# A change to a kernel

A Trainium2 kernel in raw Bass. Each change is traced through the code before it is run; then its result is given, and at the end why.

## The inputs

From the reference program:

~~~python
kernel_name = 'mk_gnn_preln_d2_gnn_r8_1206c7'
~~~

The reference program's inputs, by name, type and shape:

~~~text
x: float32 [12500, 256]
src: int32 [200000]
dst: int32 [200000]
edge_attr_16: float32 [200000, 16]
edge_attr_4: float32 [200000, 4]
L0_gnn_W_up0: float32 [64, 64]
L0_gnn_W_up1: float32 [64, 64]
L0_gnn_M1: float32 [16, 64]
L0_gnn_M2: float32 [64, 64]
L0_gnn_M3: float32 [64, 64]
L0_gnn_M4: float32 [64, 256]
L0_gnn_W_lin0: float32 [64, 64]
L0_gnn_W_lin1: float32 [64, 64]
L0_gnn_Wsc0: float32 [64, 64]
L0_gnn_Wsc1: float32 [64, 64]
L0_gnn_Wc0: float32 [64, 5]
L0_gnn_Wc1: float32 [64, 4]
L0_gnn_WB0: float32 [64, 64]
L0_gnn_WB1: float32 [64, 64]
L0_gnn_gamma0: float32 [64]
L0_gnn_beta0: float32 [64]
L0_gnn_gamma1: float32 [64]
L1_gnn_W1: float32 [256, 256]
L1_gnn_al1: float32 [4, 64]
L1_gnn_ar1: float32 [4, 64]
L1_gnn_b1: float32 [256]
L1_gnn_W2: float32 [256, 256]
L1_gnn_al2: float32 [4, 64]
L1_gnn_ar2: float32 [4, 64]
L1_gnn_b2: float32 [256]
~~~

## The kernel

This version passes the check below. Parts that the changes do not touch are left out, as marked.

~~~python
from contextlib import ExitStack
import numpy as np
import concourse.bass as bass
from concourse import mybir
F32, I32, BF16 = mybir.dt.float32, mybir.dt.int32, mybir.dt.bfloat16
ALU, ACT = mybir.AluOpType, mybir.ActivationFunctionType
X = mybir.AxisListType.X
P = 128
N, E, C, H, HID, R = 12500, 200000, 64, 4, 64, 16
D = 4 * C
NT = -(-N // P)
NP_ = NT * P
NPAIR = NT // 2
NQUAD = -(-NT // 4)
VALID = N - (NT - 1) * P
HALF = 4 * P
SBT = 32
SB = -(-E // (SBT * P))
T = SB * SBT
EP = T * P
TG = 14
TP = T // TG
CH = EP // P
# ... lines 24 to 30 stand in the diff
SPARE = 4
BIG = 1.0e30
SKIP = float(1 << 22)
EPS = 1e-5
assert FILLED > 0 and 0 < LAST <= SBT and EC <= EP and NT % 2 == 0 and T == TG * TP and EP == P * CH and T % 8 == 0 and SB % 2 == 1
class Signal:
    def __init__(self, sem, per=1, inc=1, ahead=0):
        self.sem, self.per, self.inc, self.base = sem, per, inc, ahead * per * inc
    def at(self, i, k=None, back=0):
        k = (self.per if k is None else k) - back * self.per
        return i * (self.per * self.inc) + (self.base + k * self.inc)
class Count:
    def __init__(self, sem):
        self.sem, self.n = sem, 0
# ... lines 45 to 48 left out
def bc(ap, dim, shape):
    return ap.unsqueeze(dim).to_broadcast(shape)
def col(ap, n):
    return bass.IndirectOffsetOnAxis(ap=ap[:, n:n + 1], axis=0)
# ... lines 53 to 58 left out
def program(nc, a, out):
    q = Shared()
    q.a, q.out, q.sems = a, out, []
    top = ExitStack()
    with top:
# ... lines 64 to 67 left out
        def sb(ctx, name, shape, dt=F32):
            return ctx.enter_context(nc.sbuf_tensor(unique(name), shape, dt))
        def pb(ctx, name, shape, dt=F32):
            return ctx.enter_context(nc.psum_tensor(unique(name), shape, dt))
        def sem(name):
            q.sems.append(nc.alloc_semaphore(name=unique(name)))
            return q.sems[-1]
        def dram(name, shape, dt=F32):
            return nc.dram_tensor(name, shape, dt, kind="Internal").ap()
        q.sb, q.pb, q.sem = sb, pb, sem
# ... lines 78 to 88 left out
        q.behind_d = dram("behind", (1 + P * P,))
        q.iota_f = sb(top, "iota_f", [P, P])
        q.ident = sb(top, "ident", [P, P])
        q.seg_add, q.seg_back, q.seg_mul = (sb(top, "seg_" + n, [P, SB * H * (SBT + 1)], BF16) for n in ("add", "back", "mul"))
        q.samep = sb(top, "samep", [P, CH])
        q.chunk_node, q.chunk_at, q.chunk_head, q.chunk_fix = (sb(top, "chunk_" + n, [P, 1], I32) for n in ("node", "at", "head", "fix"))
        q.chunk_link = sb(top, "chunk_link", [P, H])
        q.chunk_whole = sb(top, "chunk_whole", [H, P])
        q.head_idx = sb(top, "head_idx", [TP, TG], I32)
        q.fix_idx = sb(top, "fix_idx", [TP, TG], I32)
        q.row_idx = sb(top, "row_idx", [P, P], I32)
        q.first_idx = sb(top, "first_idx", [P, P], I32)
        q.unit = sb(top, "unit", [P, 2 * H])
        q.eps_c = sb(top, "eps_c", [P, 1])
        q.stat = sb(top, "stat", [P, 4])
        q.wl = sb(top, "wl", [P, 2, C])
        q.wbd, q.wsd = (sb(top, n, [P, 2, P]) for n in ("wbd", "wsd"))
        q.wc, q.gmm = sb(top, "wc", [P, 9]), sb(top, "gmm", [P, 3])
# ... lines 107 to 130 left out
def head(nc, q):
    a, sb, pb = q.a, q.sb, q.pb
    line = a["dst_line"]
    B, XB, EB = 3, 5, 4
    LAG = 6
    with ExitStack() as c:
        ii = sb(c, "ii", [P, P], I32)
        d, dp = sb(c, "d", [TP, TG, P], I32), sb(c, "dp", [TP, TG, 2], I32)
        same, pos, lp = (sb(c, n, [TP, TG, P]) for n in ("same", "pos", "lp"))
# ... lines 140 to 154 left out
        ps = [pb(c, f"ps_s{k}", [P, 4, P]) for k in range(2)]
        hist, pre = pb(c, "hist", [P, P]), pb(c, "pre", [P, 1])
        pT = [pb(c, f"pT{b}", [P, 2, 2 * P]) for b in range(2)]
        pU = [pb(c, f"pU{b}", [P, 2, D]) for b in range(2)]
# ... lines 159 to 168 left out
        own = Count(q.sem("hd_pool"))
        made = {"lay": []}
        lay = [(src, dst, g0) for src, dst in ((lp, q.lastpos), (same, q.whole)) for g0 in range(0, TG, 4)]
# ... lines 172 to 174 left out
        with nc.Block(no_gpsimd_drain=True) as block:
            @block.vector
            def _(eng):
                def flags():
                    n = dv.up(eng.memset(same[:, :, P - 1:P], 0.0))
                    eng.wait_ge(s_d, 32)
                    n = dv.up(eng.tensor_tensor(same[:, :, 0:P - 1], d[:, :, 0:P - 1], d[:, :, 1:P], ALU.is_equal))
# ... lines 182 to 190 left out
                    made["pos"] = dv.up(eng.tensor_scalar(pos[:, :, :], same[:, :, :], -1.0, 1.0, ALU.mult, ALU.add))
                    eng.wait_ge(dv.sem, k)
                    for j, v in enumerate((hi, lo)):
                        made["oh"] = dv.up(eng.tensor_tensor(oh[:, j, :, :], bc(v[:, :], 2, [TP, TG, P]),
                                                             bc(q.iota_f[:TP, :], 1, [TP, TG, P]), ALU.is_equal))
                    eng.wait_ge(dv.sem, made["pos"])
                    n = dv.up(eng.tensor_tensor(pos[:, :, :], pos[:, :, :], bc(q.iota_f[:TP, :], 1, [TP, TG, P]), ALU.mult))
                    eng.wait_ge(dv.sem, n)
                    made["lp"] = dv.up(eng.tensor_tensor_scan(flat(lp), flat(same), flat(pos), 0.0, ALU.mult, ALU.add))
                def counts():
# ... lines 201 to 210 left out
                    made["whole"] = dv.up(eng.tensor_copy(same[:, :, :], bc(wh[:, :], 2, [TP, TG, P])))
# ... lines 212 to 251 left out
                def before(i):
                    here = slice(2 * i, 2 * i + 2)
# ... lines 254 to 258 left out
                    n = dv.up(eng.tensor_tensor(le[:, i % 2, :, :], ends[i % EB][:, :, :], bc(q.node_id[:, here], 2, [P, 2, P]), ALU.is_le))
# ... lines 260 to 272 left out
                for i in range(NPAIR):
# ... lines 274 to 282 left out
                    for j in range(compared(i - 1), compared(i)):
                        before(j)
                eng.wait_ge(dv.sem, made["lay"][-1])
            @block.gpsimd
            def _(eng):
                eng.iota(ii[:, :], pattern=[[1, P]], base=0, channel_multiplier=0).then_inc(s_io, 1)
                n = own.up(eng.memset(q.ident[:, :], 0.0))
                eng.wait_ge(own.sem, n)
                eng.affine_select(out=q.ident[:, :], in_=q.ident[:, :], compare_op=ALU.not_equal, fill=1.0, base=0,
                                  pattern=[[-1, P]], channel_multiplier=1).then_inc(s_id, 1)
                n = own.up(eng.memset(q.upper[:, :], 1.0))
                eng.wait_ge(own.sem, n)
                eng.affine_select(out=q.upper[:, :], in_=q.upper[:, :], compare_op=ALU.is_gt, fill=0.0, base=0,
                                  pattern=[[1, P]], channel_multiplier=-1).then_inc(s_up, 1)
                eng.iota(fi_i[:, :], pattern=[[TP * P, TG]], base=0, channel_multiplier=P).then_inc(s_fi, 1)
                eng.iota(q.chunk_at[:, :], pattern=[[1, 1]], base=-1, channel_multiplier=CE)
                eng.iota(q.node_id[:, :], pattern=[[P, P]], base=0, channel_multiplier=1).then_inc(s_nid, 1)
# ... lines 300 to 302 left out
                for i in range(NPAIR):
                    if i >= EB:
                        eng.wait_ge(s_le, i - EB + 1)
                    for k in range(2):
                        eng.indirect_dma_start(out=ends[i % EB][:, k, :], out_offset=None, in_=a["dst_rows"],
                                               in_offset=col(q.cut_idx, 2 * i + k)).then_inc(s_end[i % EB], 16)
# ... lines 309 to 346 left out
            def _(eng):
# ... lines 348 to 358 left out
                def laid(n):
                    src, dst, g0 = lay[n]
                    eng.wait_ge(dv.sem, max(made["lp"] if src is lp else made["whole"], made["lay"][n - 2] if n > 1 else 0))
# ... lines 362 to 391 left out
            def _(eng):
# ... lines 393 to 397 left out
                for i in range(NPAIR + 1):
# ... lines 399 to 408 left out
                    if i > 0:
# ... lines 410 to 413 left out
                        eng.activation(up[p % B][:, :, :], pU[p % 2][:, :, :], ACT.Copy).then_inc(s_row, 1)
def layer0_edges(nc, q):
    a, sb, pb = q.a, q.sb, q.pb
    B = 4
    K = 2 * B
    BOTH = 3
    with ExitStack() as c:
# ... lines 421 to 423 left out
        at = sb(c, "at", [4 * R, 2, HALF])
        sh = sb(c, "sh", [P, B, 8, 4])
        gb = sb(c, "gb", [P, B, 8, 5, C])
# ... lines 427 to 439 left out
        s_at = [Signal(q.sem(f"at{m}"), inc=16, ahead=1) for m in range(2)]
        s_sh = [Signal(q.sem(f"sh{g}"), inc=16) for g in range(B)]
        s_g = [Signal(q.sem(f"g{k}"), per=4, inc=16) for k in range(K)]
        s_mm = Signal(q.sem("mm"), per=6)
        s_si = Signal(q.sem("si"), per=6)
        s_mm.base = s_si.base = 4
        s_pt = Signal(q.sem("pt"), per=K)
        s_ts = Signal(q.sem("ts"), per=K)
        s_sq = Signal(q.sem("sq"), per=K)
        s_sel = Signal(q.sem("sel"), per=K, ahead=1)
        s_use = Signal(q.sem("use"), per=K, ahead=1)
        s_msg = Signal(q.sem("msg"), per=K, ahead=1)
        s_sum = Signal(q.sem("sum"), per=K, ahead=1)
        s_ev = Signal(q.sem("ev"), per=K, ahead=1)
        s_st = [Signal(q.sem(f"st{k}"), per=2, inc=16, ahead=1) for k in range(4)]
        dv = Signal(q.sem("dv"), per=4 * K, ahead=1)
# ... lines 456 to 466 left out
        with nc.Block() as block:
            @block.sync
            def _(eng):
                for s in s_st:
                    eng.sem_inc(s.sem, s.base)
# ... lines 472 to 475 left out
                def body(i, last):
                    for k in range(1, K + 1):
                        eng.wait_ge(s_ev.sem, s_ev.at(i, k - 1))
                        eng.nop(nofuse=True)
                        eng.dma_start(out_v[i * K + (k - 1), :, :, :], ost[:, (k - 1) % 4, :, :]).then_inc(s_st[(k - 1) % 4].sem, 16)
                        if k in (4, 8) and not last:
                            eng.wait_ge(s_mm.sem, s_mm.at(i, radial[k]))
                            eng.nop(nofuse=True)
                            features(i + 2, k // 4 - 1)
                        if k % 2 == 0 and not last:
                            eng.wait_ge(s_msg.sem, s_msg.at(i, k))
                            eng.nop(nofuse=True)
                            harmonics(i + 1, group(k))
# ... lines 489 to 499 left out
                for m, done in ((0, 1), (1, 4)):
                    eng.wait_ge(s_mm.sem, done)
                    features(1, m)
                over(eng, body)
                eng.wait_ge(s_ev.sem, s_ev.at(SB - 1, K))
                eng.dma_start(out_v[SB * K, :, :, :], ost[:, K % 4, :, :]).then_inc(s_st[K % 4].sem, 16)
                eng.wait_ge(s_st[0].sem, s_st[0].at(SB - 1) + 16)
                for s in s_st[1:]:
                    eng.wait_ge(s.sem, s.at(SB - 1))
                for m in range(2):
                    eng.wait_ge(s_at[m].sem, 16 * (SB + 1))
            @block.gpsimd
            def _(eng):
                def body(i, last):
                    for k in range(1, K + 1):
                        eng.wait_ge(s_use.sem, s_use.at(i, k, back=1))
                        eng.nop(nofuse=True)
                        for j in range(filled(last, k)):
                            eng.indirect_dma_start(out=gb[:, group(k), half(k) + j, 0:4, :].rearrange("p a c -> p (a c)"), out_offset=None,
                                                   in_=q.table0[:, :],
                                                   in_offset=bass.IndirectOffsetOnAxis(ap=q.src[:, (i * K + k - 1) * 4 + j:(i * K + k - 1) * 4 + j + 1], axis=0)).then_inc(s_g[k - 1].sem, 16)
# ... lines 521 to 523 left out
            def _(eng):
                eng.sem_inc(s_sum.sem, s_sum.base - 1)
# ... lines 526 to 539 left out
                def sums(i, k):
# ... lines 541 to 547 left out
                    ins.then_inc(s_sum.sem, 1)
# ... lines 549 to 558 left out
                def body(i, last):
                    for k in range(1, K + 1):
                        if not (last and k == K):
                            eng.wait_ge(s_use.sem, s_use.at(i, k - 1))
                            if k in (4, 8):
                                eng.wait_ge(s_si.sem, s_si.at(i, radial[k] - 1))
                            eng.nop(nofuse=True)
                            paths(k + 1)
                        sums(i, k - 1)
                        if k in radial and not (last and k > 2):
                            eng.wait_ge(s_si.sem, s_si.at(i, radial[k] - 1))
                            if k in (4, 8):
                                m = k // 4 - 1
                                eng.wait_ge(s_at[m].sem, s_at[m].at(i, 1))
                                eng.nop(nofuse=True)
                                first_layer(m)
                            else:
                                eng.nop(nofuse=True)
                                next_layer((k - 1) % 4)
# ... lines 578 to 580 left out
            def _(eng):
                eng.sem_inc(s_ev.sem, s_ev.base - 1)
                eng.sem_inc(s_sel.sem, s_sel.base)
# ... lines 584 to 591 left out
                def choose(i, k):
                    eng.wait_ge(s_sq.sem, s_sq.at(i, k))
                    eng.wait_ge(s_sum.sem, s_sum.at(i, k - 4))
# ... lines 595 to 601 left out
                def evac(i, k):
                    eng.wait_ge(s_sum.sem, s_sum.at(i, k))
                    eng.wait_ge(s_st[k % 4].sem, s_st[k % 4].at(i, k // 4))
                    eng.activation(ost[:, k % 4, :, :], po[:, :, :], ACT.Copy).then_inc(s_ev.sem, 1)
# ... lines 606 to 612 left out
                def body(i, last):
                    for k in range(1, K + 1):
                        if not (last and k == K):
                            if k % 2 == 0:
                                eng.wait_ge(s_sh[group(k + 1)].sem, s_sh[group(k + 1)].at(i + k // K))
                            scaled(i, k + 1)
                        choose(i, k)
                        if not (last and k == K):
                            squares(i, k + 1)
                        evac(i, k - 1)
                        if k in radial and not (last and k > 2):
                            eng.wait_ge(s_mm.sem, s_mm.at(i, radial[k]))
                            silu({0: r[0][:, :, :], 1: r[1][:, :, :], 2: r3[:, 1 - pair(k), :, :]}[k % 4])
# ... lines 626 to 628 left out
            def _(eng):
                eng.sem_inc(s_use.sem, s_use.base - 1)
                eng.memset(m1[:, :], 0.0)
                eng.memset(m23[:, :, :], 0.0).then_inc(s_wz, 1)
                eng.sem_inc(dv.sem, dv.base - 3)
# ... lines 634 to 637 left out
                eng.sem_inc(s_msg.sem, s_msg.base - 1)
                eng.wait_ge(s_w, 160)
                eng.tensor_scalar(m4[:, 3 * C:D], m4[:, 3 * C:D], float(np.float32(1.0) / np.sqrt(np.float32(3.0))), None, ALU.mult).then_inc(s_m4, 1)
# ... lines 641 to 646 left out
                def dot_products(i, k, last):
                    rows, factors = tiles(k)
                    n = filled(last, k)
                    if n > 0:
                        eng.wait_ge(s_g[k - 1].sem, s_g[k - 1].at(i, n))
# ... lines 652 to 659 left out
                def body(i, last):
                    for k in range(1, K + 1):
                        b, n = k % 4, 4 * (k - 1)
                        ahead = not (last and k == K)
                        j, up = (k + 1, 0) if k < K else (1, 1)
                        rows, factors = tiles(k)
                        x0, x1 = rows[:, :, 0, :], rows[:, :, 1:4, :]
                        s1 = bc(factors[:, :, 1:4], 3, [P, 4, 3, C])
                        w = pt[k % 2][:, :, :].rearrange("p t (a c) -> p t a c", c=C)
                        both = parts[:, b:b + 5:4, :, 0, :].rearrange("p s t c -> p t s c")
                        eng.wait_ge(s_ts.sem, s_ts.at(i, k))
                        eng.tensor_tensor(w[:, :, 1, :], x0, w[:, :, 1, :], ALU.mult).then_inc(dv.sem, 1)
                        total(i, k - 1)
                        eng.wait_ge(s_sum.sem, s_sum.at(i, k - 4))
                        eng.wait_ge(dv.sem, dv.at(i, n + 1))
                        eng.tensor_tensor(msg[:, b, :, 1:4, :], bc(w[:, :, 1, :], 2, [P, 4, 3, C]), s1, ALU.mult)
                        if ahead:
                            dot_products(i + up, j, last).then_inc(dv.sem, 1)
                        eng.tensor_tensor(tmp[:, b, :, 1:4, :], x1, bc(w[:, :, 2, :], 2, [P, 4, 3, C]), ALU.mult)
                        if ahead:
                            eng.wait_ge(dv.sem, dv.at(i, n + 2))
                            dot_first(j).then_inc(dv.sem, 1)
                        eng.wait_ge(dv.sem, dv.at(i, n))
                        eng.tensor_tensor(both, rows[:, :, 0::4, :], w[:, :, 0::3, :], ALU.mult).then_inc(s_use.sem, 1)
                        if ahead:
                            eng.wait_ge(dv.sem, dv.at(i, n + 3))
                            dot_second(j).then_inc(dv.sem, 1)
# ... lines 687 to 693 left out
def stitch(nc, q):
    a, sb, pb = q.a, q.sb, q.pb
    CK, W = T // 4, SBT + 1
    with ExitStack() as c:
# ... lines 698 to 704 left out
        first, base, after = (sb(c, n, [P, 1]) for n in ("first", "base", "after"))
# ... lines 706 to 722 left out
        with nc.Block(no_gpsimd_drain=True) as block:
# ... lines 724 to 745 left out
            def _(eng):
# ... lines 747 to 749 left out
                def segments(n):
                    if n == 0:
# ... lines 752 to 758 left out
                        eng.tensor_tensor(q.samep[:, 0:CE], c0[:, :], c1[:, :], ALU.is_equal).then_inc(s_seg, 1)
# ... lines 760 to 766 left out
                    elif n == 4:
                        eng.tensor_copy(base[:, :], q.chunk_at[:, :])
                        eng.tensor_scalar(after[:, :], q.samep[:, 0:1], -SKIP, SKIP, ALU.mult, ALU.add)
                        eng.tensor_tensor_scan(lead[:, 1:], q.samep[:, 1:CE], q.samep[:, 1:CE], 1.0, ALU.mult, ALU.mult).then_inc(s_seg, 1)
                    elif n == 5:
                        eng.wait_ge(s_seg, 2)
                        eng.tensor_tensor(q.chunk_link[:, :], q.samep[:, 0:1].to_broadcast([P, H]), lead[:, CE - 1:CE].to_broadcast([P, H]), ALU.mult)
                        eng.tensor_reduce(first[:, :], lead[:, :], X, ALU.add).then_inc(s_seg, 1)
# ... lines 775 to 808 left out
                def carried(x, j):
                    ts = slice(x * CK, (x + 1) * CK)
# ... lines 811 to 814 left out
                    first = 0.0 if x == 0 else cb[:, j, x * CK:x * CK + 1]
# ... lines 816 to 819 left out
                def joined(x, gs):
                    src = ps[(len(pairs) + x) % 2][:TP, :, :]
                    rows = hd[:, gs[0]:gs[-1] + 1, 0:D]
# ... lines 823 to 825 left out
                    eng.tensor_tensor(rows, rows, src.rearrange("p (g j) c -> p g (j c)", j=2), ALU.add).then_inc(s_fin, 1)
# ... lines 827 to 840 left out
            def _(eng):
# ... lines 842 to 851 left out
                def back(x, gs):
# ... lines 853 to 870 left out
            def _(eng):
                def tails_across(x, gs):
                    eng.wait_ge(s_in, x + 1)
                    eng.activation(tT[:, :, across(gs)].rearrange("p j (g t) -> p g j t", t=TP),
                                   ps[x % 2][:, :, 0:TP].rearrange("p (g j) t -> p g j t", j=2), ACT.Copy).then_inc(s_tev, 1)
# ... lines 876 to 882 left out
            def _(eng):
                for g in range(TG):
                    eng.indirect_dma_start(out=hd[:, g, :], out_offset=None, in_=q.sums0_x, element_offset=q.spare,
                                           in_offset=col(q.head_idx, g)).then_inc(s_hd, 16)
# ... lines 887 to 892 left out
def chunk_stitch(nc, q, name):
    sb, pb = q.sb, q.pb
    with ExitStack() as c:
# ... lines 896 to 905 left out
        s_tl, s_hd, s_fix, s_max, s_cm, s_cmT, s_fac, s_exp, s_row, s_dif = (
            q.sem(f"{name}_{n}") for n in ("tl", "hd", "fix", "max", "cm", "cmT", "fac", "exp", "row", "dif"))
# ... lines 908 to 912 left out
        with nc.Block(no_gpsimd_drain=True) as block:
# ... lines 914 to 917 left out
            def _(eng):
                eng.indirect_dma_start(out=hd[:, :], out_offset=None, in_=q.sums1_x, in_offset=col(q.chunk_head, 0)).then_inc(s_hd, 16)
# ... lines 920 to 924 left out
            def _(eng):
# ... lines 926 to 948 left out
                eng.tensor_tensor(by_head(tl[:, 0:D]), by_head(tl[:, 0:D]), bc(rows4[:, AL, :], 2, [P, H, C]), ALU.mult).then_inc(s_tl2, 1)
# ... lines 950 to 991 left out
            def _(eng):
# ... lines 993 to 999 left out
                eng.activation(tT[:, :, :], pt[:, D:2 * D].rearrange("p (j e) -> p j e", j=2), ACT.Copy).then_inc(s_tev, 1)
def tiles_of(g):
    return range(4 * g, min(4 * g + 4, NT))
def layer0_update(nc, q):
    a, sb, pb = q.a, q.sb, q.pb
    RB = 3
    with ExitStack() as c:
# ... lines 1007 to 1009 left out
        rows = q.x
# ... lines 1011 to 1023 left out
        s_row, s_hs = ([q.sem(f"up_{n}{b}") for b in range(RB)] for n in ("row", "hs"))
# ... lines 1025 to 1030 left out
        with nc.Block() as block:
            @block.sync
            def _(eng):
                def load(g):
                    w = width(g)
                    for k in range(2):
                        n0 = 4 * g * P + k * w
                        for h in range(2):
                            eng.dma_start(hs[g % RB][half(k), h::2, 0:w], q.hT_d[half(h), :, n0:n0 + w]).then_inc(s_hs[g % RB], 16)
# ... lines 1040 to 1056 left out
            def _(eng):
                for g in range(NQUAD):
                    if g >= RB:
                        eng.wait_ge(s_pG, g - RB + 1)
                    for x, t in enumerate(tiles_of(g)):
                        eng.indirect_dma_start(out=rows[g % RB][:, x, :], out_offset=None, in_=q.sums0_x, element_offset=q.spare,
                                               in_offset=col(q.row_idx, t)).then_inc(s_row[g % RB], 16)
            @block.vector
            def _(eng):
# ... lines 1066 to 1103 left out
                def scores(k):
# ... lines 1105 to 1108 left out
                    for j, y in enumerate((pp, rr)):
                        eng.tensor_reduce(q.we[:, j, D + k * H:D + (k + 1) * H], y[:, :].rearrange("p (h c) -> p h c", c=C), X, ALU.add).then_inc(s_we, 1)
# ... lines 1111 to 1178 left out
            def _(eng):
                def across(g):
# ... lines 1181 to 1184 left out
                    eng.activation(gT[g % 2][:, :, 0:n], pG[:, :, 0:n], ACT.Copy).then_inc(s_gT, 1)
# ... lines 1186 to 1192 left out
                def results(g):
# ... lines 1194 to 1202 left out
                    eng.activation(q.oT[:, g, :, 0:w], pO[:, :, 0:w], ACT.Copy).then_inc(s_o, 1)
# ... lines 1204 to 1213 left out
def layer0_norm_and_gat_nodes(nc, q):
    a, sb, pb = q.a, q.sb, q.pb
    B = 3
    with ExitStack() as c:
# ... lines 1218 to 1235 left out
        with nc.Block(no_gpsimd_drain=True) as block:
# ... lines 1237 to 1268 left out
            def _(eng):
# ... lines 1270 to 1295 left out
                def results(g):
# ... lines 1297 to 1303 left out
                    eng.tensor_tensor(f[g % 2][:, 0:m, :], pF[:, 0:m, 0:GR], bc(bias[:, :], 1, [P, m, GR]), ALU.add).then_inc(s_f, 1)
# ... lines 1305 to 1310 left out
            def _(eng):
                def back(g):
# ... lines 1313 to 1335 left out
                for g in range(NQUAD + 2):
                    if g < NQUAD:
                        back(g)
# ... lines 1339 to 1343 left out
            def _(eng):
                def normed(g):
# ... lines 1346 to 1348 left out
                    eng.activation(o[:, 1:4, :], o[:, 1:4, :], ACT.Copy, scale=q.stat[:, 2:3]).then_inc(s_n, 1)
# ... lines 1350 to 1366 left out
def gat_output(nc, q, n):
    a, sb, pb = q.a, q.sb, q.pb
    B, F = 4, 3
    with ExitStack() as c:
        rows = [sb(c, f"rows{b}", [P, 4, GR]) for b in range(B)]
        v = [sb(c, f"v{b}", [P, 4, D]) for b in range(B)]
        XB = n
        ex = [pb(c, f"ex{b}", [P, 4, D]) for b in range(XB)]
# ... lines 1375 to 1379 left out
        moved = lambda g, m: 16 * sum(size(y) for y in range(g % m, g + 1, m))
        times = lambda g, m: g // m + 1
        if n == 1:
# ... lines 1383 to 1388 left out
            pZ = pb(c, "pZ", [P, 2, 4 * P])
            pF = pb(c, "pF", [P, 4, 512])
            s_w, s_we, s_pZ, s_h, s_pF, s_f = (q.sem(f"o{n}_" + y) for y in ("w", "we", "pZ", "h", "pF", "f"))
            s_tab, s_sc = ([q.sem(f"o{n}_{y}{b}") for b in range(F)] for y in ("tab", "sc"))
        else:
            rd = pb(c, "rd", [P, 2, 4, H])
            x1 = [sb(c, f"x1{b}", [P, 4, D]) for b in range(B)]
            s_x1, s_out = ([q.sem(f"o{n}_{y}{b}") for b in range(B)] for y in ("x1", "out"))
        with nc.Block(no_gpsimd_drain=n == 1) as block:
            @block.sync
            def _(eng):
                if n == 1:
                    eng.dma_start(bias[:, 0:D], a["L1_gnn_b2"].partition_broadcast(P)).then_inc(s_w, 16)
                    eng.dma_start(we[:, :, 0:D], a["L1_gnn_W2"].rearrange("(j p) c -> p j c", p=P)).then_inc(s_w, 16)
                    for k, y in enumerate(("al", "ar")):
# ... lines 1404 to 1421 left out
            def _(eng):
                def gather(g):
                    if g >= B:
                        eng.wait_ge(s_v, g - B + 1)
                    for i, t in enumerate(tiles_of(g)):
                        eng.indirect_dma_start(out=rows[g % B][:, i, :], out_offset=None, in_=q.sums1_x,
                                               in_offset=col(q.row_idx, t)).then_inc(s_row[g % B], 16)
                def scatter(g):
                    eng.wait_ge(s_f, g + 1)
                    for i, t in enumerate(tiles_of(g)):
                        eng.indirect_dma_start(out=q.er_start, out_offset=col(q.first_idx, t), in_=f[g % F][:, i, FR:GR],
# ... lines 1433 to 1446 left out
            def _(eng):
                def scaled(g):
                    m, r, o = size(g), rows[g % B], v[g % B]
# ... lines 1450 to 1459 left out
                    eng.tensor_tensor(o[:, 0:m, :].rearrange("p t (h c) -> p t h c", c=C), r[:, 0:m, 0:D].rearrange("p t (h c) -> p t h c", c=C),
                                      bc(w, 3, [P, m, H, C]), ALU.mult).then_inc(s_v, 1)
                def elu(g):
# ... lines 1463 to 1466 left out
                    else:
# ... lines 1468 to 1470 left out
                        eng.tensor_tensor(o[:, 0:m, 0:C], e[:, 0:m, 0:C], x1[g % B][:, 0:m, 0:C], ALU.add)
                        u, y = (z[:, 0:m, C:D].rearrange("p t (c x) -> p t c x", x=3) for z in (o, e))
                        eng.tensor_tensor(u, y, x1[g % B][:, 0:m, C:D].rearrange("p t (x c) -> p t c x", c=C), ALU.add).then_inc(s_u, 1)
                if n == 1:
                    eng.memset(bias[:, D:], 0.0)
                    eng.wait_ge(s_w, 64)
                    for k in range(2):
                        m = dv.up(eng.tensor_tensor(wt[:, :, :], we[:, :, 0:D], bc(alr[:, k, :], 1, [P, 2, D]), ALU.mult))
                        eng.wait_ge(dv.sem, m)
                        eng.tensor_reduce(we[:, :, D + k * H:D + (k + 1) * H],
                                          wt[:, :, :].rearrange("p j (h c) -> p j h c", c=C), X, ALU.add).then_inc(s_we, 1)
                        eng.wait_ge(s_we, k + 1)
                def results(g):
# ... lines 1484 to 1488 left out
                    eng.tensor_tensor(f[g % F][:, 0:m, :], pF[:, 0:m, 0:GR], bc(bias[:, :], 1, [P, m, GR]), ALU.add).then_inc(s_f, 1)
# ... lines 1490 to 1498 left out
            def _(eng):
# ... lines 1500 to 1507 left out
                def across(g):
# ... lines 1509 to 1512 left out
                    eng.activation(hT[g % 2][:, :, 0:m], pZ[:, :, 0:m], ACT.Copy).then_inc(s_h, 1)
# ... lines 1514 to 1518 left out
            if n == 1:
                @block.tensor
                def _(eng):
# ... lines 1522 to 1529 left out
                    def features(g):
                        eng.wait_ge(s_h, g + 1)
                        if g > 0:
                            eng.wait_ge(s_f, g)
                        for i in range(size(g)):
                            for j in range(2):
                                ins = eng.matmul(pF[:, i, 0:GR], hT[g % 2][:, j, i * P:(i + 1) * P], we[:, j, :], start=j == 0, stop=j == 1)
                        ins.then_inc(s_pF, 1)
                    eng.wait_ge(s_we, 2)
                    for g in range(NQUAD + 1):
                        if g > 0:
                            features(g - 1)
                        if g < NQUAD:
# ... lines 1543 to 1549 stand in the diff
    with ExitStack() as c:
        held = sb(c, f"held{n}", [P, H, CE])
        ini = sb(c, f"ini{n}", [P, H])
        ix = sb(c, f"ix_g{n}", [P, CE], I32)
        gb = sb(c, f"gb_g{n}", [P, B, SBT, GR])
# ... lines 1555 to 1564 stand in the diff
        s_g = [Signal(q.sem(nm(f"g{p}")), per=SBT, inc=16) for p in range(B)]
        s_ge = [q.sem(nm(f"ge{x}")) for x in range(len(ENDS))]
        s_d = Signal(q.sem(nm("d")))
# ... lines 1568 to 1581 stand in the diff
        with nc.Block(no_gpsimd_drain=True) as block:
            @block.sync
            def _(eng):
                def body(s, p):
                    eng.wait_ge(s_seg.sem, s_seg.at(s))
                    eng.wait_ge(s_sum.sem, s_sum.at(s))
# ... lines 1588 to 1595 stand in the diff
                for x, ts in enumerate((slice(0, SBT), slice(SBT, CE))):
                    eng.dma_start(ix[:, ts], a["src_chunks"][:, ts]).then_inc(s_ix[x], 16)
                eng.dma_start(ch, q.er_start[0:EC, :].rearrange("(p e) h -> p (e h)", p=P)).then_inc(s_ch, 16)
                eng.dma_start(q.sums1_x[EC:, 0:D], a[f"L1_gnn_b{n}"].unsqueeze(0).to_broadcast([EP + 1 - EC, D])).then_inc(s_none, 16)
                eng.dma_start(q.sums1_x[EC:EP, D:GR].rearrange("(p r) c -> p r c", p=P), bc(q.unit[:, :], 1, [P, (EP - EC) // P, GR - D])).then_inc(s_none, 16)
                eng.dma_start(q.sums1_x[EP:, D:GR], q.unit[0:1, :]).then_inc(s_none, 16)
                for s in range(SB - 2):
                    body(s, s % B)
                for x, e in enumerate(ENDS):
                    end(x, *e)
                for p in range(B):
                    eng.wait_ge(s_st[p].sem, s_st[p].base + 16 * (sum(1 for s in range(SB - 2) if s % B == p)
                                                                 + sum(len(stores(x, t0, t1)) for x, (s, t0, t1) in enumerate(ENDS) if s % B == p)))
                eng.wait_ge(s_none, 48)
            @block.gpsimd
            def _(eng):
                def rows(s, j, p, signal):
                    eng.indirect_dma_start(out=gb[:, p, j, 0:FR], out_offset=None, in_=q.table1[:, :],
                                           in_offset=bass.IndirectOffsetOnAxis(ap=ix[:, s * SBT + j:s * SBT + j + 1], axis=0)).then_inc(signal, 16)
                def free(s, i, p):
                    if p == B - 1:
                        eng.wait_ge(s_held, H * SPANS)
# ... lines 1618 to 1624 stand in the diff
                    for j in range(SBT):
                        rows(s, j, s % B, s_g[s % B].sem)
                for x, (s, t0, t1) in enumerate(ENDS):
                    if t0 == 0:
                        free(s, s // B, s % B)
                    for j in range(t0, t1):
# ... lines 1631 to 1637 stand in the diff
                    eng.wait_ge(s_den.sem, s_den.at(s))
# ... lines 1639 to 1655 stand in the diff
                        nonlocal made
                        made += 1
                        ins.then_inc(s_dv, 1)
                        return made
                    def after(k):
                        eng.wait_ge(s_dv, k)
                    rows = gb[:, p, :, :]
                    here = bass.ds(first, m)
                    add_m, back_m, mul_m = masks
# ... lines 1665 to 1671 stand in the diff
                    eng.wait_ge(s_seg.sem, s_seg.at(s, back=1))
                    eng.tensor_copy(lead(ee), carry(mm_))
                    eng.wait_ge(*arrived)
                    k_el = own(eng.tensor_tensor(x, rows[:, t0:t1, D:FR].rearrange("p t h -> p h t"), held[:, :, here], ALU.add))
                    after(k_el)
                    k_el = own(eng.scalar_tensor_tensor(x, x, 0.2, x, ALU.mult, ALU.max))
                    after(k_el)
                    k_fs = own(eng.tensor_tensor_scan(line(fs, m), add_m, line(ee, m), -BIG, ALU.add, ALU.max))
                    after(k_fs)
                    k_mm = own(eng.tensor_tensor_scan(line(mm_, m)[:, ::-1], back_m, line(fs, m)[:, ::-1], -BIG, ALU.add, ALU.max))
# ... lines 1682 to 1713 stand in the diff
                    m = t1 - t0
                    add, back, mul = (y[:, :].rearrange("p (h t) -> p h t", h=H) for y in masks)
                    flags = q.samep[:, s * SBT + t0:s * SBT + t1]
                    eng.memset(add[:, :, 0:1], -BIG).then_inc(s_mask, 1)
                    eng.memset(back[:, :, 0:1], -BIG).then_inc(s_mask, 1)
                    eng.memset(mul[:, :, 0:1], 0.0).then_inc(s_mask, 1)
                    eng.tensor_copy(mul[:, :, 1:], bc(flags, 1, [P, H, m])).then_inc(s_mask, 1)
                    eng.tensor_scalar(add[:, :, 1:], bc(flags, 1, [P, H, m]), BIG, -BIG, ALU.mult, ALU.add).then_inc(s_mask, 1)
                    eng.tensor_scalar(back[:, :, 1:], bc(flags[:, ::-1], 1, [P, H, m]), BIG, -BIG, ALU.mult, ALU.add).then_inc(s_mask, 1)
                eng.wait_ge(s_ini, 16)
                eng.wait_ge(s_ch, 16)
                for x, e0 in enumerate(range(0, CE, SPAN)):
                    es = slice(e0, min(e0 + SPAN, CE))
                    for h in range(H):
                        first = ini[:, h:h + 1] if x == 0 else held[:, h, e0 - 1:e0]
                        if x > 0:
                            eng.wait_ge(s_held, (x - 1) * H + h + 1)
                        eng.tensor_tensor_scan(held[:, h, es], q.samep[:, es], ch.rearrange("p (e h) -> p e h", h=H)[:, es, h], first, ALU.mult, ALU.add).then_inc(s_held, 1)
                eng.wait_ge(s_held, H * SPANS)
# ... lines 1733 to 1750 stand in the diff
    from concourse import mybir as _mybir
    from concourse.bass_utils import run_bass_kernel_spmd as _run
    by_plane = lambda y: _np.concatenate([y[:, :C], y[:, C:].reshape(-1, C, 3).transpose(0, 2, 1).reshape(-1, 3 * C)], axis=1)
    x = by_plane(_np.asarray(inputs["x"]))
    src, dst = _np.asarray(inputs["src"]), _np.asarray(inputs["dst"])
    pad = EP - E
    srcp = _np.concatenate([src, _np.zeros(pad + SPARE * 1024, src.dtype)])
    dstp = _np.concatenate([dst, _np.full(pad, N, dst.dtype)])
    rbf = _np.concatenate([_np.asarray(inputs["edge_attr_16"]), _np.zeros((pad + SPARE * 1024, R), _np.float32)])
    sh = _np.concatenate([_np.asarray(inputs["edge_attr_4"]), _np.zeros((pad + SPARE * 1024, 4), _np.float32)])
    arrays = {
        "x": _np.concatenate([x, _np.zeros((NP_ - N, D), x.dtype)]),
        "src_tiles": srcp[:EP].reshape(T, P).T,
        "src_chunks": _np.concatenate([srcp[:EC].reshape(P, CE), _np.zeros((P, CH - CE + 2 * SBT), src.dtype)], axis=1),
# ... lines 1765 to 1780 left out
~~~

## The check

Each version is built for the chip and then run in the instruction-level simulator with its race detector on. The run must end, and the outputs must be finite and agree with the reference within bounds. A version can fail by a data race, a semaphore race, a deadlock, NaN or inf, wrong values, a read of memory that it has not written, or a refusal by the build. The simulator fills memory that was never written with NaN and refuses most reads of bytes that still belong to an earlier tile.

## Change 1, to the kernel above

~~~diff
--- before.py
+++ after.py
@@ -24,7 +24,7 @@
 CE = -(-E // P)
 EC = P * CE
 LAST = CE - (SB - 1) * SBT
-ENDS = [(SB - 2, 0, 16), (SB - 2, 16, SBT)] + [(SB - 1, t, min(t + m, LAST)) for t, m in ((0, 15), (15, 17)) if t < LAST]
+ENDS = [(SB - 2, 0, 16), (SB - 2, 16, SBT)] + [(SB - 1, t, min(t + m, LAST)) for t, m in ((0, 16), (16, 16)) if t < LAST]
 FILLED = min(8, CE - (T - 8))
 GR = D + 2 * H
 FR = D + H
@@ -1543,7 +1543,7 @@
                             turned(g)
 def gat_edges(nc, q, n):
     a, sb, pb = q.a, q.sb, q.pb
-    NQ, B, W = SBT // 4, 3, SBT + 1
+    NQ, B, W = SBT // 8, 3, SBT + 1
     LOOPS = (SB - 2) // B
     SPAN = 224
     SPANS = -(-CE // SPAN)
@@ -1555,10 +1555,12 @@
         ch = gb[:, B - 1, :, :].rearrange("p t f -> p (t f)")[:, 0:CE * H]
         ee, dn = (sb(c, f"{x}{n}", [P, H, W]) for x in ("ee", "dn"))
         fs, mm_, ww = (pb(c, f"{x}{n}", [P, H, W]) for x in ("fs", "mm_", "ww"))
-        wv = [pb(c, f"wv{k}_{n}", [P, 4, D]) for k in range(2)]
+        wv = pb(c, f"wv_{n}", [P, 8 * D])
+        tot = [sb(c, f"tot{k}_{n}", [P, 8 * D]) for k in range(2)]
+        going = [sb(c, f"going{k}_{n}", [P, 8 * D], BF16) for k in range(2)]
+        short = {m: sb(c, f"short{m}_{n}", [P, m * D], BF16) for m in sorted({(t1 - t0) % 8 for _, t0, t1 in ENDS} - {0})}
         same = sb(c, f"same_g{n}", [P, SBT])
         end_masks = [[sb(c, f"end_{y}{x}_{n}", [P, H * (t1 - t0 + 1)], BF16) for y in ("add", "back", "mul")] for x, (_, t0, t1) in enumerate(ENDS)]
-        acc = sb(c, f"acc_g{n}", [P, D])
         nm = lambda x: f"{x}_g{n}"
         s_ini, s_ch, s_held, s_none = (q.sem(nm(x)) for x in ("ini", "ch", "held", "none"))
         s_ix = [q.sem(nm(f"ix{x}")) for x in range(2)]
@@ -1568,14 +1570,19 @@
         s_w = Signal(q.sem(nm("w")))
         s_den = Signal(q.sem(nm("den")))
         s_seg = Signal(q.sem(nm("seg")), ahead=1)
-        s_sum = Signal(q.sem(nm("sum")), per=NQ, ahead=2)
+        s_sum = Signal(q.sem(nm("sum")), per=NQ, ahead=1)
+        s_scan = Signal(q.sem(nm("scan")), per=NQ, ahead=1)
+        s_go = Signal(q.sem(nm("go")), per=NQ)
+        s_col = q.sem(nm("col"))
         s_st = [Signal(q.sem(nm(f"st{p}")), inc=16, ahead=1) for p in range(B)]
         s_dv = q.sem(nm("dv"))
         s_mask = q.sem(nm("mask"))
         out_v = q.sums1.rearrange("(p e) c -> p e c", p=P)
-        quads = lambda t0, t1: [slice(t, min(t + 4, t1)) for t in range(t0, t1, 4)]
-        stores = lambda x, t0, t1: [(ts, k + 1) for k, ts in enumerate(quads(t0, t1))] if x == len(ENDS) - 1 else [(slice(t0, t1), len(quads(t0, t1)))]
-        summed = lambda x: s_sum.at(SB - 2, 0) + sum(len(quads(t0, t1)) for _, t0, t1 in ENDS[:x])
+        octs = lambda t0, t1: [slice(t, min(t + 8, t1)) for t in range(t0, t1, 8)]
+        stores = lambda x, t0, t1: [(ts, k + 1) for k, ts in enumerate(octs(t0, t1))] if x == len(ENDS) - 1 else [(slice(t0, t1), len(octs(t0, t1)))]
+        done = lambda x: sum(len(octs(t0, t1)) for _, t0, t1 in ENDS[:x])
+        summed = lambda x: s_sum.at(SB - 2, 0) + done(x)
+        by_row = lambda y, m: y[:, 0:m * D].rearrange("p (c t) -> p t c", t=m)
         line = lambda y, m: y[:, :, :].rearrange("p h t -> p (h t)")[:, 0:H * (m + 1)]
         heads = lambda y, m: line(y, m).rearrange("p (h t) -> p h t", h=H)
         assert SB % B == 1 and B == 3
@@ -1588,8 +1595,8 @@
                     eng.dma_start(out_v[:, s * SBT:(s + 1) * SBT, :], gb[:, p, :, :]).then_inc(s_st[p].sem, 16)
                 def end(x, s, t0, t1):
                     eng.wait_ge(s_seg.sem, s_seg.at(SB - 2 + x))
-                    for ts, done in stores(x, t0, t1):
-                        eng.wait_ge(s_sum.sem, summed(x) + done)
+                    for ts, last in stores(x, t0, t1):
+                        eng.wait_ge(s_sum.sem, summed(x) + last)
                         eng.dma_start(out_v[:, s * SBT + ts.start:s * SBT + ts.stop, :], gb[:, s % B, ts, :]).then_inc(s_st[s % B].sem, 16)
                 for s in s_st:
                     eng.sem_inc(s.sem, s.base)
@@ -1618,7 +1625,6 @@
                     if s < 2:
                         eng.wait_ge(s_ix[s], 16)
                     eng.wait_ge(s_st[p].sem, s_st[p].at(i, back=1))
-                    eng.wait_ge(s_sum.sem, s_sum.at(s, 1, back=2))
                 eng.indirect_dma_start(out=ini[:, :], out_offset=None, in_=q.er_d, in_offset=col(q.chunk_node, 0)).then_inc(s_ini, 16)
                 for s in range(SB - 2):
                     free(s, s // B, s % B)
@@ -1631,7 +1637,10 @@
                         rows(s, j, s % B, s_ge[x])
             @block.scalar
             def _(eng):
-                def body(s, p, t0, t1):
+                def spread(s, k, first, scanned):
+                    eng.wait_ge(s_scan.sem, scanned)
+                    eng.activation(going[k % 2][:, :].rearrange("p (c t) -> p c t", t=8)[:, :, 1:], bc(q.samep[:, bass.ds(first + 1, 7)], 1, [P, D, 7]), ACT.Copy).then_inc(s_go.sem, 1)
+                def body(s, p, t0, t1, before, ahead):
                     m = t1 - t0
                     eng.wait_ge(s_d.sem, s_d.at(s))
                     eng.activation(heads(ww, m), heads(ee, m), ACT.Exp).then_inc(s_w.sem, 1)
@@ -1639,17 +1648,29 @@
                     for k, y in enumerate((dn, mm_)):
                         ins = eng.activation(gb[:, p, t0:t1, D + k * H:D + (k + 1) * H], heads(y, m)[:, :, 1:].rearrange("p h t -> p t h"), ACT.Copy)
                     ins.then_inc(s_seg.sem, 1)
+                    for k, ts in enumerate(octs(t0, t1)):
+                        eng.wait_ge(s_scan.sem, before + k + 1)
+                        eng.activation(gb[:, p, ts, 0:D], by_row(tot[k % 2], ts.stop - ts.start), ACT.Copy).then_inc(s_sum.sem, 1)
+                        if ahead[k] is not None:
+                            spread(s, k, ahead[k], before + k + 1)
                 eng.sem_inc(s_seg.sem, s_seg.base)
+                eng.wait_ge(s_col, 1)
+                for k in range(2):
+                    spread(0, k, 8 * k, s_scan.base)
+                starts = lambda s: [(s * SBT + 8 * (k + 2)) for k in range(NQ)]
                 with eng.Fori(0, LOOPS) as i:
                     for p in range(B):
-                        body(i * B + p, p, 0, SBT)
+                        body(i * B + p, p, 0, SBT, s_scan.at(i * B + p, 0), starts(i * B + p))
                 for p in range(B - 1):
-                    body(LOOPS * B + p, p, 0, SBT)
+                    body(LOOPS * B + p, p, 0, SBT, s_scan.at(LOOPS * B + p, 0), starts(LOOPS * B + p))
+                pieces = [(s * SBT + ts.start, ts.stop - ts.start == 8) for s, t0, t1 in ENDS for ts in octs(t0, t1)] + 2 * [(0, False)]
                 for x, (s, t0, t1) in enumerate(ENDS):
-                    body(SB - 2 + x, s % B, t0, t1)
+                    n0 = done(x)
+                    body(SB - 2 + x, s % B, t0, t1, s_scan.at(SB - 2, 0) + n0,
+                         [pieces[n0 + k + 2][0] if pieces[n0 + k + 2][1] else None for k in range(len(octs(t0, t1)))])
             @block.vector
             def _(eng):
-                def body(s, p, t0, t1, first, masks, arrived, before, behind, m_before):
+                def body(s, p, t0, t1, first, masks, arrived, before, m_last, m_before, go):
                     m = t1 - t0
                     made = 0
                     def own(ins):
@@ -1665,7 +1686,7 @@
                     lead = lambda y: heads(y, m)[:, :, 0:1]
                     carry = lambda y: heads(y, m_before)[:, :, m_before:m_before + 1]
                     x = heads(ee, m)[:, :, 1:]
-                    eng.wait_ge(s_sum.sem, before)
+                    eng.wait_ge(s_scan.sem, before)
                     eng.nop(nofuse=True)
                     eng.sem_clear(s_dv)
                     eng.tensor_copy(same[:, 0:m], q.samep[:, here])
@@ -1682,32 +1703,51 @@
                     after(k_mm)
                     eng.tensor_tensor(heads(ee, m), heads(ee, m), heads(mm_, m), ALU.subtract).then_inc(s_d.sem, 1)
                     eng.wait_ge(s_w.sem, s_w.at(s))
+                    behind = by_row(tot[1], m_last)[:, m_last - 1, :]
+                    acc = tot[0][:, 0:D]
+                    eng.wait_ge(s_sum.sem, before - 1)
                     eng.tensor_tensor(acc[:, :].rearrange("p (h c) -> p h c", c=C), behind.rearrange("p (h c) -> p h c", c=C),
                                       lead(ww).to_broadcast([P, H, C]), ALU.mult)
+                    blocks = octs(0, m)
                     def weighted(k):
-                        n = min(4, m - 4 * k)
-                        f = rows[:, t0 + 4 * k:t0 + 4 * k + n, 0:D].rearrange("p t (h c) -> p t h c", c=C)
-                        w = heads(ww, m)[:, :, 1 + 4 * k:1 + 4 * k + n].rearrange("p h t -> p t h")
-                        return eng.tensor_tensor(wv[k % 2][:, 0:n, :].rearrange("p t (h c) -> p t h c", c=C), f, bc(w, 3, [P, n, H, C]), ALU.mult)
+                        ts = blocks[k]
+                        n = ts.stop - ts.start
+                        f = rows[:, t0 + ts.start:t0 + ts.stop, 0:D].rearrange("p t (h c) -> p t h c", c=C)
+                        w = heads(ww, m)[:, :, 1 + ts.start:1 + ts.stop].rearrange("p h t -> p t h")
+                        return eng.tensor_tensor(by_row(wv, n).rearrange("p t (h c) -> p t h c", c=C), f, bc(w, 3, [P, n, H, C]), ALU.mult)
                     k_w = own(weighted(0))
                     after(k_w)
                     k_dn = own(eng.tensor_tensor(lead(ww), lead(ww), carry(dn), ALU.mult))
                     after(k_dn)
                     eng.tensor_tensor_scan(line(dn, m), mul_m, line(ww, m), 0.0, ALU.mult, ALU.add).then_inc(s_den.sem, 1)
-                    for t in range(m):
-                        k, j = divmod(t, 4)
-                        row = acc[:, :] if t == 0 else rows[:, t0 + t - 1, 0:D]
-                        eng.drain()
-                        ins = eng.scalar_tensor_tensor(rows[:, t0 + t, 0:D], row, same[:, t:t + 1], wv[k % 2][:, j, :], ALU.mult, ALU.add)
-                        if t == m - 1:
-                            ins.then_inc(s_sum.sem, min(2, len(quads(t0, t1))))
-                        if j == 0 and 4 * (k + 1) < m:
-                            if k == 0:
-                                weighted(1)
-                            else:
-                                weighted(k + 1).then_inc(s_sum.sem, 1)
-                eng.sem_inc(s_sum.sem, s_sum.base)
-                eng.memset(gb[:, B - 1, SBT - 1, 0:D], 0.0)
+                    for k, ts in enumerate(blocks):
+                        t, n = ts.start, ts.stop - ts.start
+                        row = acc[:, :] if k == 0 else by_row(tot[(k - 1) % 2], 8)[:, 7, :]
+                        top = by_row(wv, n)[:, 0, :]
+                        if k > 0:
+                            eng.wait_ge(s_scan.sem, before + k)
+                            after(k_w)
+                        k_s = own(eng.scalar_tensor_tensor(top, row, same[:, t:t + 1], top, ALU.mult, ALU.add))
+                        if k > 0:
+                            eng.wait_ge(s_sum.sem, before + k - 1)
+                        if n == 8:
+                            eng.wait_ge(s_go.sem, go + k + 1)
+                        after(k_s)
+                        mask = going[k % 2] if n == 8 else short[n]
+                        eng.tensor_tensor_scan(tot[k % 2][:, 0:n * D], mask[:, :], wv[:, 0:n * D], 0.0, ALU.mult, ALU.add).then_inc(s_scan.sem, 1)
+                        if k + 1 < len(blocks):
+                            k_w = own(weighted(k + 1))
+                for y in going:
+                    ins = eng.memset(y[:, :].rearrange("p (c t) -> p c t", t=8)[:, :, 0:1], 0.0)
+                ins.then_inc(s_col, 1)
+                for s, t0, t1 in ENDS:
+                    if (t1 - t0) % 8:
+                        m = (t1 - t0) % 8
+                        y = short[m][:, :].rearrange("p (c t) -> p c t", t=m)
+                        eng.memset(y[:, :, 0:1], 0.0).then_inc(s_mask, 1)
+                        eng.tensor_copy(y[:, :, 1:], bc(q.samep[:, s * SBT + t1 - m + 1:s * SBT + t1], 1, [P, D, m - 1])).then_inc(s_mask, 1)
+                eng.memset(tot[1][:, :], 0.0)
+                eng.sem_inc(s_scan.sem, s_scan.base)
                 eng.memset(dn[:, :, :], 0.0)
                 eng.memset(mm_[:, :, :], -BIG)
                 for masks, (s, t0, t1) in zip(end_masks, ENDS):
@@ -1733,18 +1773,19 @@
                 def whole(i, p):
                     s = i * B + p
                     body(s, p, 0, SBT, s * SBT, [y[:, bass.ds(s * (H * W), H * W)] for y in (q.seg_add, q.seg_back, q.seg_mul)],
-                         (s_g[p].sem, s_g[p].at(i)), s_sum.at(s, 0), gb[:, (p - 1) % B, SBT - 1, 0:D], SBT)
+                         (s_g[p].sem, s_g[p].at(i)), s_scan.at(s, 0), 8, SBT, s_go.at(s, 0))
                 with eng.Fori(0, LOOPS) as i:
                     for p in range(B):
                         whole(i, p)
                 for p in range(B - 1):
                     whole(LOOPS, p)
-                eng.wait_ge(s_mask, 6 * len(ENDS))
+                eng.wait_ge(s_mask, 6 * len(ENDS) + 2 * len(short))
                 for x, (s, t0, t1) in enumerate(ENDS):
                     p = s % B
                     body(SB - 2 + x, p, t0, t1, s * SBT + t0, [y[:, :] for y in end_masks[x]],
-                         (s_ge[x], 16 * (t1 - t0)), summed(x),
-                         gb[:, p, t0 - 1, 0:D] if t0 else gb[:, (p - 1) % B, SBT - 1, 0:D], ENDS[x - 1][2] - ENDS[x - 1][1] if x else SBT)
+                         (s_ge[x], 16 * (t1 - t0)), s_scan.at(SB - 2, 0) + done(x),
+                         8 - (-(ENDS[x - 1][2] - ENDS[x - 1][1])) % 8 if x else 8, ENDS[x - 1][2] - ENDS[x - 1][1] if x else SBT,
+                         s_go.at(SB - 2, 0) + sum(ts.stop - ts.start == 8 for _, u0, u1 in ENDS[:x] for ts in octs(u0, u1)))
 def kernel(**inputs):
     import numpy as _np
     import concourse.bacc as _bacc
~~~

### Trace

1. Hunks in order.
- `ENDS`' last pairs become (0, 16) and (16, 16), cut at `LAST`.
- `NQ` becomes `SBT // 8`.
- PSUM `wv` becomes one `[P, 8*D]` tensor; SBUF `tot`, `going` and `short` are added and `acc` is dropped.
- `s_sum` goes to `ahead=1`; `s_scan`, `s_go` and `s_col` are added; `quads` becomes `octs`, with `done`, `summed` and `by_row`.
- Sync `end` renames a variable.
- Gpsimd `free` loses its `s_sum` wait.
- Scalar gains `spread`, the copies `tot` to `gb`, and the increments of `s_sum`.
- Vector uses `s_scan` for entry, block scans into `tot`, mask set-up, and `sem_inc(s_scan.sem, s_scan.base)`.
- The calls pass new counts.

2. Constants. E=200000 gives SB=49, CE=1563 and LAST=1563-1536=27. `ENDS` is (47,0,16), (47,16,32), (48,0,16), (48,16,27). `octs` gives two blocks in each; the last has lengths 8 and 3. `short` holds only m=3. NQ=4, LOOPS=15, so whole bodies are s=0..46.

3. Space. New SBUF bytes per partition are tot 16384, going 8192 and short 1536, less acc 1024, so +25088. Local total: held 25008 + ini 16 + ix 6252 + gb 101376 + ee/dn 1056 + tot/going/short 26112 + same 128 + end masks 1512 = 161460. The printed top-level tensors are seg 38808, samep 6272, iota/ident 1024, chunk tensors 544, head/fix 112, row/first 1024, unit/eps/stat 52, wl/wbd/wsd 2560 and wc/gmm 48, together 50444. The sum is 211904 against about 212,800 (about 208 KiB, from the Trainium skill's SBUF size table). That is about 900 bytes of room before padding; rounding to 32 bytes adds about 600. Lines 107 to 130 are left out, so other live tensors cannot be counted. On the printed lines it fits narrowly. PSUM `wv` takes 8192 bytes, as the two old tensors did.

4. Operands. Is the new block scan legal? `tensor_tensor_scan(tot..., mask, wv...)` reads bf16 SBUF and fp32 PSUM, one PSUM input, and writes SBUF. `scalar_tensor_tensor(top, row, same..., top)` has one PSUM tensor input and an fp32 PSUM output. The skill's PSUM page allows one PSUM tensor input for a Vector instruction, so both are legal.

5. Values. `by_row` puts t innermost inside each column c. The mask is 0 at t=0 and samep[first+1..first+7] elsewhere, so the scan restarts per column, and the carry enters through `top`. For k=0 the carry is `acc`; for k=1 it is `tot[0]` row 7. `behind` is `tot[1]` row 7, zeroed at first by `memset(tot[1])`. After a whole body k=3 lands in `tot[1]`; after an end body k=1 does too. The arithmetic holds.

6. Counts of `s_scan`. per=4 and ahead=1 give base=4, and `at(s,0)`=4s+4. Vector executes `eng.sem_inc(s_scan.sem, s_scan.base)`, so the value is 4 before body 0. Each whole body adds 4, so body 1 enters at 8 and body 46 at 188. Vector's entry wait `before`=4 at s=0 is met.

7. `s_go`: base 0, and scalar issues two spreads before the loop, after `wait_ge(s_col, 1)` and `wait_ge(s_scan.sem, 4)`. Vector needs go+1=1 for k=0 and 2 for k=1. Both can be met; the column memset comes before `s_col`, and vector sets `s_col` and `s_scan` before any body.

8. Counts of `s_sum`. It is declared `per=NQ, ahead=1`, so base=4, and `at(s)`=4s+8. Who supplies the 4? The old line was vector's `eng.sem_inc(s_sum.sem, s_sum.base)`. The diff deletes it, and in its place stands the `s_scan` increment. Scalar has only `eng.sem_inc(s_seg.sem, s_seg.base)`. Sync seeds only `s_st`. Gpsimd seeds nothing. The printed lines and hunks of `gat_edges` cover lines 1544 to 1750 without a gap, so no unseen line of the function can hold it. The only remaining increments are scalar's `ACT.Copy).then_inc(s_sum.sem, 1)` in `body`. `s_sum` therefore starts at 0.

9. Does body 0 need the seed? Vector reaches `eng.wait_ge(s_w.sem, s_w.at(s))`, which scalar's Exp meets. Next comes `eng.wait_ge(s_sum.sem, before - 1)` with before=4, a wait for 3. Scalar in body 0 waits `s_den` ≥ 1 before copying dn. Vector issues that scan only after the `s_sum` wait. Even past it, scalar's copy needs `s_scan` ≥ before+0+1=5, which only vector's first block scan raises from 4.

10. Can anything else raise `s_sum` to 3? `spread` increments `s_go`, not `s_sum`. Sync only waits on it (8 at s=0). So vector waits for 3 at value 0, scalar waits for `s_den`, sync waits for `s_seg.at(0)`=2 at value 1, and gpsimd stops at `s_st` when it wants slot 0 again for s=3. The cycle is closed on the first trip and on every schedule.

11. With the seed absent, later trips are moot. The intended numbers were consistent: body 1 would wait for 7 of 8, leaving the last block's copy out of `tot[1]` to the later `before + k - 1` waits. The `s_sum` wait removed from `free` had held gathers off the previous slot's last row; the carry now lives in `tot[1]`, so that removal opens nothing.

12. Weighing. The space sum is narrow, and its unprinted part could make the build refuse, but the printed lines fit. The missing seed is certain: in the first `gat_edges` body vector asks `s_sum` for 3, and its only producer sits behind vector. The forecast is a hang in the simulator.

Verdict before the run: it deadlocks (chance of passing: 4 in 100).

### Result

The version deadlocked.

~~~text
DeadlockException: Deadlock detected!
simulate(): machine quiescent with 10 timeline(s) still parked — deadlock:
  Core 0: ACT waits for DVE, DVE waits for ACT.
  The program has branches, so an instruction said to be still to come may never run.
  Core 0: ACT is stuck at I-19449 (Activation, kernel.py:1649): den_g1_1 (Sem136) is 0 and must be >= 1. DVE I-19858 (TensorScalarPtr, kernel.py:1722) would add 1, but comes 4 instructions after I-19853, where DVE is stuck; 8 more instructions would add to it.
  Core 0: DVE is stuck at I-19853 (TensorTensor, kernel.py:1709): sum_g1_1 (Sem138) is 0 and must be >= 3. ACT I-19456 (Activation, kernel.py:1653) would add 1, but comes 3 instructions after I-19449, where ACT is stuck; 27 more instructions would add to it.
  Core 0: PE is stuck at I-20336 (EventSemaphore, just before kernel.py:971): barrier_Pool_Activation_PE_DVE_SP_release (Sem97) is 0 and must be >= 1. PL I-20342 (EventSemaphore, just before kernel.py:919) would add 4, but comes 2951 instructions after I-14969, where PL is stuck; 5 more instructions would add to it.
  Core 0: PL is stuck at I-14969 (Reg
~~~

## Trying a fix

Step 8 found this. In the message DVE, at line 1709, wants `sum_g1_1` at 3 and reads 0, while ACT, at line 1649, wants `den_g1_1` at 1. A repair must supply the base of 4; ACT is now the only incrementer, so its prologue is the place.

~~~diff
--- before.py
+++ after.py
@@ -1655,4 +1655,5 @@
                             spread(s, k, ahead[k], before + k + 1)
                 eng.sem_inc(s_seg.sem, s_seg.base)
+                eng.sem_inc(s_sum.sem, s_sum.base)
                 eng.wait_ge(s_col, 1)
                 for k in range(2):
~~~

With 4 in place the first wait for 3 passes, and each whole body adds four copies, so body s starts toward 4s+4 and the ends start at 192, as `summed` expects. All increments come from one engine in order. The build already ran, so space is settled. The remaining risk is a hazard that the hang hid, chiefly `weighted(k + 1)` overwriting `wv` straight behind the scan that reads it. That weighs less than the matching counts. Chance of passing: 81 in 100.

The patched version failed with a data race.

~~~text
RaceCondition: Single-core race (core 0)
WRITE(wv_1_1) without proper synchronization with prior op READ(wv_1_1) which is DVE instruction #4483, but this WRITE is only synchronized with DVE instructions through #4482.
Prior Instruction I-19867 : DVE TensorScalarPtr wait:S[dv_g1_1]>=7 out=[dt.float32@tot0_1_1_set:[[2048, 128], [1, 2048]]] in=[dt.bfloat16@going0_1_1_set:[[2048, 128], [1, 2048]], 0, dt.float32@wv_1_1_set:[[2048, 128], [1, 2048]]] op0=AluOpType.mult reverse0=False op1=AluOpType.add reverse1=False apply_transpose=False is_tensor_scalar_addr=False is_scalar_tensor_tensor=True is_tensor_tensor_scan=True negate_second_output=False  update:S[scan_g1_1]++1
[cut]
~~~

### A second try, on top of the first

The first fault is gone: the deadlock no longer shows, and a race that it hid does. The message is cut after the prior instruction. That instruction is the block scan, which reads `wv` under wait 7 on `dv_g1_1`: five `own` calls up to `k_mm`, then `k_w` and `k_dn`, make 7, and the first `k_s` makes 8, so a wait for 7 falls in the scan of a later block or rests on a different count. Let `own` be recounted: el, el, fs and mm are 4, `k_w` 5, `k_dn` 6, `k_s` 7. It is thus block 0's scan. Then `weighted(k + 1)` writes the same single `wv` with no wait on that scan. Change 1 merged the two `wv` buffers and dropped the drains. A wait for `before + k + 1` on `s_scan`, ahead of each next `weighted`, must separate them; the next body's entry wait covers the last block.

~~~diff
--- before.py
+++ after.py
@@ -1738,4 +1738,5 @@
                         eng.tensor_tensor_scan(tot[k % 2][:, 0:n * D], mask[:, :], wv[:, 0:n * D], 0.0, ALU.mult, ALU.add).then_inc(s_scan.sem, 1)
                         if k + 1 < len(blocks):
+                            eng.wait_ge(s_scan.sem, before + k + 1)
                             k_w = own(weighted(k + 1))
                 for y in going:
~~~

The scan itself raises `s_scan` to `before + k + 1`, and vector is its only incrementer, so the new wait cannot close a cycle and covers the scan's read of `wv` before the overwrite. No count changes. The left risk is a further hazard on `tot`, `going` or `gb`, or a wrong value, which the race stopped short of showing; recounting their waits finds none, so passing is likely. Chance of passing: 80 in 100.

The patched version passed the check.

The first run bears out the missing seed, the second the `wv` race; the patched version was not run on a chip. Both patches cure. The new wait leaves the next block's wait for `before + k` redundant; moving that wait would serve. The last try's "five `own` calls up to `k_mm`" and "the first `k_s` makes 8" are false: four and 7, as its recount says, so wait 7 fits block 0 alone. In the same body block k's scan waits for 7 + 2k, so the try's "falls in the scan of a later block or rests on a different count" is false too.

## Why change 1 failed

A wait needs an increment that can run before it. This rule comes from the code and the message. Before the change vector both seeded `s_sum` and raised it, so its first threshold was met from vector's own prologue. The cycle consists of real semaphore waits, so a chip would hang too. The hang guide in the Trainium skill lists unsatisfiable semaphore waits as a cause. The chip case was not run.

The second fault has its own rule, which the race message gives: a compute instruction's write over bytes that it does not itself read, but that an earlier compute instruction of the same engine reads, must be ordered after that instruction's completion, and issue order alone does not satisfy the check. Before the change two `wv` tensors alternated, and an `eng.drain()` stood before each row's instruction, so the last read of a buffer was over before `weighted` wrote it again.

The trace in hindsight. The forecast was right, and by the real cause. Step 8 decided it, by asking who supplies the base of 4 after the deleted seed. Steps 9 and 10 then closed the cycle.

The recount in step 3 holds: 161460 + 50444 = 211904 bytes, about 900 short of about 212,800. Step 3 left the fit open because of left-out lines 107 to 130. This version reached the simulator, so its allocations did fit.

The trace named no second fault, and there was one. Steps 4 and 5 asked whether the block scan is legal and its values right, but not what keeps `weighted(k + 1)` from overwriting `wv` while scan k still reads it. With the seed supplied, the check refused exactly that, and the patched version, with a wait there, passed. The first try's forecast had named this hazard as the chief risk and weighed it too lightly.

To carry over. When a change moves a semaphore's increments to another engine and adds a new counter beside it, check that every `Signal` with a nonzero base still gets that base, from a `sem_inc` or from increments in a prologue. Then work out the first body's wait from a starting value of 0. When it also merges two alternating buffers or drops a drain, look for the wait or drain that now separates each overwrite from the last read, on the same engine too.
